# A change to a kernel

A Trainium2 kernel in raw Bass. Each change is traced through the code before it is run; then its result is given, and at the end why.

## The inputs

From the reference program:

~~~python
kernel_name = 'mk_audio_tower_d1_tok_audfeat512_r4_c4c472'
~~~

The reference program's inputs, by name, type and shape:

~~~text
x: float32 [32, 125, 23]
L0_tok_W: float32 [128, 115]
L0_tok_b: float32 [128]
L0_tok_gamma: float32 [128]
L0_tok_beta: float32 [128]
L0_attn_edge_index: int32 [2, 8192]
L0_attn_edge_attr: float32 [8192, 3]
L0_attn_q_w: float32 [128, 128]
L0_attn_q_b: float32 [128]
L0_attn_k_w: float32 [128, 128]
L0_attn_k_b: float32 [128]
L0_attn_v_w: float32 [128, 128]
L0_attn_v_b: float32 [128]
L0_attn_o_w: float32 [128, 128]
L0_attn_o_b: float32 [128]
L0_attn_eb_w: float32 [8, 3]
L0_attn_eb_b: float32 [8]
L0_ffn_Wr: float32 [128, 8]
L0_ffn_br: float32 [8]
L0_ffn_W1: float32 [8, 128, 512]
L0_ffn_b1: float32 [8, 512]
L0_ffn_W2: float32 [8, 512, 128]
L0_ffn_b2: float32 [8, 128]
~~~

## The kernel

This version passes the check below. Parts that the changes do not touch are left out, as marked.

~~~python
from contextlib import ExitStack
import numpy as np
import concourse.bass as bass
from concourse import mybir
F32 = mybir.dt.float32
BF16 = mybir.dt.bfloat16
I32 = mybir.dt.int32
ALU = mybir.AluOpType
ACT = mybir.ActivationFunctionType
AX = mybir.AxisListType
EPS = 1e-5
B, TF, DI = 32, 125, 23
CTX = 5
L = TF - CTX + 1
N = B * L
D = 128
H, HD = 8, 16
HB = 32
HG = 4
SEG = (L - 1) // 4
RUN = (SEG + CTX) * DI
CH = 4 * L
NCH = N // CH
PL = 2 * L
NP = B // 2
NEDGE = 8192
EF = NEDGE // 128
EG = 8
E, F = 8, 512
FC = F // 128
NT = (N + E * 127) // 128
RING = 12
NOROW = 8192
CAP = 4352
EARLY = 5
WX = E + D + 1
ROW = 2 * D + 2
GROUPS = tuple((b, 4) for b in range(0, B, 4))
NG = len(GROUPS)
B1 = GROUPS[EARLY - 1][0] + GROUPS[EARLY - 1][1]
NT1 = (B1 * L - E * 127 + 127) // 128
NT2 = NT - NT1
def build(nc, x, tok_W, tok_b, gamma, beta, edge_index, edge_attr, q_w, q_b, k_w, k_b, v_w, v_b, o_w, o_b,
          eb_w, eb_b, Wr, br, W1, b1, W2, b2, out):
    with ExitStack() as ctx:
        def sb(name, shape, dt=F32):
            return ctx.enter_context(nc.sbuf_tensor(name, shape, dt))
        def sem(name):
            return ctx.enter_context(nc.semaphore(name))
        region_d = nc.dram_tensor("region_d", [E * CAP, ROW], F32, kind="Internal").ap()
        psS = ctx.enter_context(nc.psum_tensor("psS", [128, 4, 512], F32))
        psO = ctx.enter_context(nc.psum_tensor("psO", [128, 512], F32))
        psU = ctx.enter_context(nc.psum_tensor("psU", [128, 512], F32))
        psB = ctx.enter_context(nc.psum_tensor("psB", [128, 2, 512], F32))
# ... lines 55 to 57 left out
        before = sb("before", [128, 128], BF16)
        ones_bf = sb("ones_bf", [128, 128], BF16)
# ... lines 60 to 129 left out
        V = sb("V", [128, 2, 2, H, HB])
        nmax = sb("nmax", [128, 128])
        PT = sb("PT", [128, 2, HG, 2, L])
# ... lines 133 to 146 left out
        picked_row = sb("picked_row", [128, 4, E])
# ... lines 148 to 167 left out
        again = sb("again", [128, NT2], BF16)
        part0 = sb("part0", [128, 1])
        mask = sb("mask", [128, NT], I32)
# ... lines 171 to 190 left out
        s_max, s_rd, s_on, s_qm, s_h1, s_sq2, s_x2 = map(sem, "s_max s_rd s_on s_qm s_h1 s_sq2 s_x2".split())
        s_kT, s_Vs, s_lg, s_sq1 = map(sem, "s_kT s_Vs s_lg s_sq1".split())
        s_exp, s_OTs, s_oT, s_h0T, s_h0k, s_xT, s_qs = map(sem, "s_exp s_OTs s_oT s_h0T s_h0k s_xT s_qs".split())
        s_v1, s_r1, s_xn, s_h0b, s_v2, s_r2 = map(sem, "s_v1 s_r1 s_xn s_h0b s_v2 s_r2".split())
        s_top = sem("s_top")
        r_oh, r_sum, r_seen, r_rank, r_pick, r_pos, r_cnt, r_chain, r_eid, r_row, r_again, r_mask, f_si = map(
            sem, "r_oh r_sum r_seen r_rank r_pick r_pos r_cnt r_chain r_eid r_row r_again r_mask f_si".split())
# ... lines 198 to 201 left out
        f_sca = [sem(f"f_sca{u}") for u in range(RING)]
        f_Xt, f_xT, f_L1, f_hA, f_hV, f_L2, f_rs, f_y = map(
            sem, "f_Xt f_xT f_L1 f_hA f_hV f_L2 f_rs f_y".split())
        f_b1, f_b1T, f_w1 = sem("f_b1"), sem("f_b1T"), sem("f_w1")
        N_CONST = 18
        PATCH_BANK = (3, 4, 5, 6, 7, 0, 3, 4)
        N_COLS, N_ROWS = 5, 4
        STEPS = B + 5
        def ranked(g):
            b0, nb = GROUPS[g]
            return b0 + nb + (5 if b0 + nb <= B - 8 else 6 if b0 + nb < B else 4)
        COUNT = ranked(EARLY - 1) + 1
        ALONG = STEPS - B
        def scatter_step(b):
            g = next(n for n, (b0, nb) in enumerate(GROUPS) if b0 <= b < b0 + nb)
            first, i = ranked(g) + 1, b - GROUPS[g][0]
            return first + (i if first < B else i // 2)
        def has(t, back, n=B):
            return 0 <= t - back < n
        def tile_out(s):
            return psB[:, 1, 0:D] if s < NT1 else (psO if s % 2 == 0 else psU)[:, 128:128 + D]
        def score_half(turned):
            return psS[0:L, :, turned * 256:turned * 256 + 256].rearrange("p j (a n) -> p j a n", a=2)[:, :, :, 0:L]
        block = ctx.enter_context(nc.Block())
        @block.sync
        def _(sp):
            sp.dma_start(edge_i[:, :, :], edge_index.rearrange("a (f p) -> f a p", p=128)).then_inc(l_edges, 16)
            sp.dma_start(tokW_sb[:, :], tok_W).then_inc(l_tokW, 16)
            for n, w in enumerate((q_w, k_w, v_w, o_w)):
                sp.dma_start(proj_in[:, n, :], w).then_inc(l_proj, 16)
            sp.dma_start(Wr_sb[:, :], Wr).then_inc(l_wr, 16)
            for n, v in enumerate((tok_b, gamma, beta, v_b, o_b)):
                sp.dma_start(col3[:, n:n + 1], v.rearrange("(p a) -> p a", a=1)).then_inc(l_cols, 16)
            sp.wait_ge(s_rowset, 4)
            for n, v in enumerate((q_b, k_b)):
                sp.dma_start(qk_row[0:1, n, :].rearrange("p (h c) -> p h c", c=HB)[:, :, 0:HD],
                             v.rearrange("(a h c) -> a h c", a=1, c=HD)).then_inc(l_qkb, 16)
            for t, v in ((br_bc, br), (ebb_bc, eb_b)):
                sp.dma_start(t[:, :], v.partition_broadcast(128)).then_inc(l_rows, 16)
            sp.dma_start(ebw_bc[:, :], eb_w.rearrange("h k -> (h k)").partition_broadcast(128)).then_inc(l_rows, 16)
            sp.dma_start(b2_bc[:, :], b2.rearrange("e d -> (e d)").partition_broadcast(128)).then_inc(l_rows, 16)
            sp.wait_ge(l_attr, 16)
            sp.dma_start(W1_sb[:, :].rearrange("d (e f) -> d e f", e=E), W1.rearrange("e d f -> d e f")).then_inc(l_ffn, 16)
            sp.dma_start(W2_sb[:, :].rearrange("h (g o) -> h g o", o=D),
                         W2.rearrange("e (c h) o -> h (e c) o", h=128)).then_inc(l_ffn, 16)
            sp.dma_start(b1_in[:, :], b1.rearrange("e (c h) -> (e c) h", h=128)).then_inc(l_ffn, 16)
            sp.wait_ge(s_pads, 2)
            sp.dma_start(region_d[0:E * CAP, :].rearrange("(e r) c -> r e c", r=CAP)[0:128, :, :],
                         pads[:, :].unsqueeze(1).to_broadcast([128, E, ROW])).then_inc(d_pads, 16)
            def first_row(s):
                return sp.value_load(row0[0:1, s:s + 1], min_val=0, max_val=E * CAP - 128)
            def load_rows(s, first):
                u = s % RING
                if s >= RING:
                    sp.wait_ge(f_sca[u], 16 * (s // RING))
                sp.dma_start(xg[:, u, :], region_d[bass.ds(first, 128), :]).then_inc(f_ld[u], 16)
            sp.wait_ge(r_row, 1)
            first = first_row(0)
            sp.wait_ge(d_early, 16 * B1)
            sp.wait_ge(d_pads, 16)
            load_rows(0, first)
            for s in range(1, NT1):
                load_rows(s, first_row(s))
            sp.wait_ge(r_row, 2)
            first = first_row(NT1)
            sp.wait_ge(d_rows, 16 * (B - B1))
            load_rows(NT1, first)
            for s in range(NT1 + 1, NT):
                load_rows(s, first_row(s))
            for u in range(RING):
                sp.wait_ge(f_sca[u], 16 * len(range(u, NT, RING)))
        @block.gpsimd
        def _(pool):
# ... lines 275 to 284 left out
            pool.memset(before[:, :], 1.0).then_inc(s_const, 1)
            pool.memset(ones_bf[:, :], 1.0).then_inc(s_const, 1)
            pool.memset(ones_e[:, :], 1.0).then_inc(s_const, 1)
            pool.memset(minus_half[:, :], -0.5).then_inc(s_const, 1)
# ... lines 289 to 332 left out
            def norm1(p):
                pool.wait_ge(s_sq1, 2 * p + 2)
                pool.tensor_scalar(var1[0:L, :], ss1[0:L, :], 1.0 / D, EPS, ALU.mult, ALU.add).then_inc(s_v1, 1)
                if p > 0:
                    pool.wait_ge(s_xn, 2 * p)
                pool.wait_ge(s_v1, p + 1)
                pool.tensor_tensor(rs1[0:L, :], var1[0:L, :], minus_half[0:L, :], ALU.pow).then_inc(s_r1, 1)
                if p > 0:
                    pool.wait_ge(s_xn_T, p)
                pool.wait_ge(s_r1, p + 1)
                pool.tensor_scalar(xn[0:L, 0, :], h0k[0:L, p % 2, 0, E:E + D], rs1[0:L, 0:1], 0.0, ALU.mult, ALU.add).then_inc(s_xn, 1)
                pool.tensor_scalar(xn[0:L, 1, :], h0k[0:L, p % 2, 1, E:E + D], rs1[0:L, 1:2], 0.0, ALU.mult, ALU.add).then_inc(s_xn, 1)
            def biased_rows(p):
                pool.wait_ge(a_ob, 1)
                pool.tensor_tensor(rows[0:L, 2 * p:2 * p + 2, 0:WX], h0k[0:L, p % 2, :, :],
                                   ob_bc[0:L, :].unsqueeze(1).to_broadcast([L, 2, WX]), ALU.add).then_inc(s_h0b, 1)
            def logits(g):
                b0, nb = GROUPS[g]
                v = b0 % 8
                if g > 1:
                    pool.wait_ge(s_top, 4 * g - 6)
                pool.wait_ge(s_r2, b0 + nb)
                pool.tensor_tensor(lg[0:L, v:v + nb, :], rows[0:L, b0:b0 + nb, 0:E],
                                   rs2[0:L, v:v + nb].unsqueeze(2).to_broadcast([L, nb, E]), ALU.mult).then_inc(s_lg, 1)
                pool.wait_ge(s_lg, 2 * g + 1)
                pool.tensor_tensor(lg[0:L, v:v + nb, :], lg[0:L, v:v + nb, :],
                                   br_bc[0:L, :].unsqueeze(1).to_broadcast([L, nb, E]), ALU.add).then_inc(s_lg, 1)
            def rstd2(b):
                c = slice(b % 4, b % 4 + 1)
                pool.wait_ge(s_sq2, b + 1)
                pool.tensor_scalar(var2[0:L, c], ss2[0:L, c], 1.0 / D, EPS, ALU.mult, ALU.add).then_inc(s_v2, 1)
                pool.wait_ge(s_v2, b + 1)
                if b >= 8:
                    pool.wait_ge(s_x2, b - 7)
                pool.tensor_tensor(rs2[0:L, b % 8:b % 8 + 1], var2[0:L, c], minus_half[0:L, 0:1], ALU.pow).then_inc(s_r2, 1)
                for g in range(NG):
                    if GROUPS[g][0] + GROUPS[g][1] == b + 1:
                        logits(g)
            def scatter_rows(b):
                g = next(n for n, (b0, nb) in enumerate(GROUPS) if b0 <= b < b0 + nb)
                pool.wait_ge(r_pos, g + 1)
                pool.wait_ge(s_x2, b + 1)
                pool.indirect_dma_start(region_d, bass.IndirectOffsetOnAxis(pos[0:L, b:b + 1], 0), rows[0:L, b, E:E + ROW], None,
                                        bounds_check=E * CAP - 1, oob_is_err=False).then_inc(d_early if b < B1 else d_rows, 16)
            def scatter_out(s):
                u = s % RING
                pool.wait_ge(f_si, s + 1)
                pool.wait_ge(f_y, s + 1)
                pool.indirect_dma_start(out, bass.IndirectOffsetOnAxis(sidx[:, s:s + 1], 0), y_out[:, u, :], None,
                                        bounds_check=N - 1, oob_is_err=False).then_inc(f_sca[u], 16)
            pool.wait_ge(s_rowid, 1)
            pool.wait_ge(l_rows, 16 * N_ROWS)
# ... lines 385 to 396 left out
                while done < B and scatter_step(done) <= t and done <= t - 8:
                    scatter_rows(done)
                    done += 1
                if t % 2 == 0 and t > 0 and p + 2 < NP:
                    norm1(p + 2)
                if has(t, 4) and t < B - 1:
                    rstd2(t - 4)
            for t in range(B, STEPS):
                if t == B + 3:
                    for b in range(done, B - 6):
                        scatter_rows(b)
                    done = B - 6
                if has(t, 4):
                    rstd2(t - 4)
                while done < B and scatter_step(done) <= t:
                    scatter_rows(done)
                    done += 1
            for b in range(done, B):
                scatter_rows(b)
            for s in range(NT):
                scatter_out(s)
        @block.scalar
        def _(act):
            act.dma_start(xs[:, :], bass.AP(x.tensor, 0, [[TF * DI, B], [SEG * DI, 4], [1, RUN]])).then_inc(l_x, 16)
            for t in range(8):
                act.wait_ge(a_xt, t + 1)
                bank = banks[PATCH_BANK[t]]
                ni = min(4, SEG - 4 * t)
                dst = patT[0:CTX * DI, :].rearrange("p (b l) -> p b l", l=L)[:, :, 0:4 * SEG] \
                    .rearrange("p b (j i) -> p i b j", i=SEG)[:, 4 * t:4 * t + ni]
# ... lines 427 to 447 left out
            def batch_norm(p):
                if p > 0:
                    act.wait_ge(s_h0, p)
                act.activation(h0T[:, :], yT[:, p * PL:(p + 1) * PL], ACT.Identity, bias=bn_ac[:, 1:2],
                               scale=bn_ac[:, 0:1]).then_inc(s_h0T, 1)
            def h0_copy(p, bank):
                act.wait_ge(s_h0, p + 1)
                if p > 1:
                    act.wait_ge(s_h0b, p - 1)
                act.activation(h0k[0:L, p % 2, :, :], bank[0:L, 0:2 * WX].rearrange("p (k d) -> p k d", k=2),
                               ACT.Identity).then_inc(s_h0k, 1)
            def xT_copy(p, bank):
                act.wait_ge(s_xn_T, p + 1)
                if p >= 2:
                    act.wait_ge(s_V, p - 1)
                act.activation(xT[:, p % 2, :], bank[:, 0:PL], ACT.Identity).then_inc(s_xT, 1)
            def q_copy(p, bank):
                act.wait_ge(s_q, p + 1)
                for g in range(2):
                    act.activation(qT[:, p % 2, g, :], bank[:, g * PL:(g + 1) * PL], ACT.Identity,
                                   bias=qk_col[:, g:g + 1], scale=0.25).then_inc(s_qs, 1)
            def v_copy(p, bank):
                act.wait_ge(s_V, p + 1)
                if p >= 2:
                    act.wait_ge(s_PV, 2 * p - 2)
                act.activation(V[0:L, p % 2, :, :, 0:HD], bank[0:L, 0:2 * D].rearrange("p (k h c) -> p k h c", k=2, c=HD),
                               ACT.Identity).then_inc(s_Vs, 1)
            tile_expert = [None, None]
            def W1_copy(s):
                e = act.value_load(eid[0:1, s:s + 1], min_val=0, max_val=E - 1)
                if s >= 2:
                    act.wait_ge(f_L1, s - 1)
                act.activation(W1_tile[:, s % 2, :], W1_sb[:, bass.ds(e * F, F)], ACT.Identity).then_inc(f_w1, 1)
                tile_expert[s % 2] = e
            def xgT_copy(s):
                act.wait_ge(f_Xt, s + 1)
                if s >= 2:
                    act.wait_ge(f_L1, s - 1)
                act.activation(xgT[:, s % 2, :], psB[:, 0, 0:128], ACT.Identity).then_inc(f_xT, 1)
            def relu(s):
                e = tile_expert[s % 2]
                act.wait_ge(f_L1, s + 1)
                if s >= 2:
                    act.wait_ge(f_L2, s - 1)
                for c in range(FC // 2):
                    ins = act.activation(hT[:, s % 2, c * 128:(c + 1) * 128], psS[:, s % 2, c * 128:(c + 1) * 128], ACT.Relu,
                                         bias=b1T[:, bass.ds(e * FC + c, 1)])
                ins.then_inc(f_hA, 1)
            def ffn_tile(s, end):
                if s + 1 < end:
                    W1_copy(s + 1)
                    xgT_copy(s + 1)
                relu(s)
# ... lines 501 to 514 left out
            def turned_copy(b):
                act.wait_ge(s_OT, b + 1)
                act.activation(oT[:, :], psO[:, 256:256 + L], ACT.Identity).then_inc(s_oT, 1)
            def exponent(b):
                act.wait_ge(s_ST, b + 1)
                if b + 1 < B:
                    act.wait_ge(s_max, b + 2)
                if b >= 2:
                    act.wait_ge(s_PV, b - 1)
                act.activation(PT[0:L, b % 2, :, :, :], score_half(1), ACT.Exp).then_inc(s_exp, 1)
            def sums_copy(b):
                act.wait_ge(s_PV, b + 1)
                act.activation(OTs[:, :, :], psO[:, 0:256].rearrange("p (a n) -> p a n", a=2)[:, :, 0:L],
                               ACT.Identity).then_inc(s_OTs, 1)
            def scaled_rows(b):
                act.wait_ge(s_r2, b + 1)
                act.activation(rows[0:L, b, WX:WX + D], rows[0:L, b, E:E + D], ACT.Identity,
                               scale=rs2[0:L, b % 8:b % 8 + 1]).then_inc(s_x2, 1)
            for t in range(B):
# ... lines 534 to 559 left out
                if t == B - 3:
                    act.wait_ge(f_b1, 1)
                    act.activation(b1T[:, :], psB[:, 1, 0:E * FC], ACT.Identity).then_inc(f_b1T, 1)
            xgT_copy(0)
            turned_copy(B - 4)
# ... lines 565 to 574 left out
                    scaled_rows(t - 5)
                xgT_copy(s + 1)
                relu(s)
                if has(t, 3):
                    turned_copy(t - 3)
                if t > B and has(t, 5):
                    scaled_rows(t - 5)
            for s in range(ALONG, NT1 - 1):
                ffn_tile(s, NT1)
            act.wait_ge(r_eid, 2)
            W1_copy(NT1)
            relu(NT1 - 1)
            xgT_copy(NT1)
            for s in range(NT1, NT):
                ffn_tile(s, NT)
        @block.vector
        def _(dve):
            links = [0]
            def link(ins, chain=a_chain, count=links):
                count[0] += 1
                ins.then_inc(chain, 1)
                dve.wait_ge(chain, count[0])
# ... lines 597 to 650 left out
            def squares1(p):
                dve.wait_ge(s_h0k, p + 1)
                if p > 0:
                    dve.wait_ge(s_v1, p)
                    dve.wait_ge(s_sq1, 2 * p)
                for k in range(2):
                    dve.scalar_tensor_tensor(out=sq1[0:L, k, :], in0=h0k[0:L, p % 2, k, E:E + D], scalar=1.0, in1=h0k[0:L, p % 2, k, E:E + D],
                                             op0=ALU.mult, op1=ALU.mult, accum_out=ss1[0:L, k:k + 1]).then_inc(s_sq1, 1)
# ... lines 659 to 675 left out
            def k_copy(p):
                dve.wait_ge(s_k, p + 1)
                if p >= 2:
                    dve.wait_ge(s_ST, 2 * p - 2)
                dve.tensor_tensor(kT[:, p % 2, :, :].rearrange("p g (k m) -> p g k m", m=L),
                                  psB[:, 0, 0:2 * PL].rearrange("p (g k m) -> p g k m", g=2, m=L),
                                  addK[:, :, :].unsqueeze(2).to_broadcast([128, 2, 2, L]), ALU.add).then_inc(s_kT, 1)
            def expert_max(g):
                b0, nb = GROUPS[g]
                v = b0 % 8
                dve.wait_ge(s_lg, 2 * g + 2)
                dve.tensor_reduce(top[0:L, 0, 0:nb], lg[0:L, v:v + nb, :], AX.X, ALU.max).then_inc(s_top, 1)
                dve.wait_ge(s_top, 4 * g + 1)
                dve.tensor_tensor(eq[0:L, 0, 0:nb, :], lg[0:L, v:v + nb, :],
                                  top[0:L, 0, 0:nb].unsqueeze(2).to_broadcast([L, nb, E]), ALU.is_equal).then_inc(s_top, 1)
            def expert_rank(g):
                b0, nb = GROUPS[g]
                dve.wait_ge(s_top, 4 * g + 2)
                dve.tensor_tensor(eq[0:L, 1, 0:nb, :], eq[0:L, 0, 0:nb, :],
                                  rank8[0:L, :].unsqueeze(1).to_broadcast([L, nb, E]), ALU.mult).then_inc(s_top, 1)
                dve.wait_ge(s_top, 4 * g + 3)
                dve.tensor_reduce(top[0:L, 1, 0:nb], eq[0:L, 1, 0:nb, :], AX.X, ALU.max).then_inc(s_top, 1)
            def expert_onehot(g):
                b0, nb = GROUPS[g]
                dve.wait_ge(s_top, 4 * g + 4)
                dve.tensor_tensor(oh_bf[0:L, b0:b0 + nb, :], rank8[0:L, :].unsqueeze(1).to_broadcast([L, nb, E]),
                                  top[0:L, 1, 0:nb].unsqueeze(2).to_broadcast([L, nb, E]), ALU.is_equal).then_inc(r_oh, 1)
            def expert_seen(g):
                b0, nb = GROUPS[g]
                dve.wait_ge(r_oh, g + 1)
                with nc.allow_low_precision("whole numbers up to 32"):
                    dve.tensor_reduce(oh_sum[0:L, :], oh_bf[0:L, b0:b0 + nb, :].rearrange("p b e -> p e b"), AX.X,
                                      ALU.add).then_inc(r_sum, 1)
                dve.wait_ge(r_sum, g + 1)
                dve.tensor_tensor(seen[0:L, g + 1, :], seen[0:L, g, :], oh_sum[0:L, :], ALU.add).then_inc(r_seen, 1)
            def rows_picked(g):
                b0, nb = GROUPS[g]
                dve.wait_ge(r_rank, g + 1)
                dve.tensor_tensor(picked_row[0:L, 0:nb, :], psO[0:L, 384:384 + nb * E].rearrange("p (b e) -> p b e", e=E),
                                  oh_bf[0:L, b0:b0 + nb, :], ALU.mult).then_inc(r_pick, 1)
            def row_places(g):
                b0, nb = GROUPS[g]
                dve.wait_ge(r_pick, g + 1)
                with nc.allow_low_precision("whole numbers"):
                    dve.tensor_reduce(pos[0:L, b0:b0 + nb], picked_row[0:L, 0:nb, :], AX.X, ALU.add).then_inc(r_pos, 1)
            rl = [0]
            def rlink(ins):
                link(ins, r_chain, rl)
            def early_tiles():
                rlink(dve.tensor_scalar(early_n[:, :], early_n[:, :], 7, None, ALU.logical_shift_right))
                rlink(dve.tensor_copy(early_f[:, 0, :], early_n[:, :]))
                rlink(dve.tensor_tensor_scan(early_f[:, 1, :], ones_e[:, :], early_f[:, 0, :], 0.0, ALU.mult, ALU.add))
                rlink(dve.tensor_scalar(early_to[:, 1:E + 1], early_f[:, 1, :], float(NT1), None, ALU.min))
                rlink(dve.tensor_tensor(early_t[:, 0:E], early_to[:, 1:E + 1], early_to[:, 0:E], ALU.subtract))
            def early_experts():
                rlink(dve.tensor_scalar(early_skip[:, :], early_t[:, 0:E], -128.0, float(CAP), ALU.mult, ALU.add))
                rlink(dve.tensor_scalar(next_row[:, :], early_t[:, 1:E + 1], 128.0, float(CAP), ALU.mult, ALU.add))
                rlink(dve.scalar_tensor_tensor(out=slot_row[:, :], in0=early_t[:, 0:1], scalar=128.0, in1=part_rows[:, :],
                                               op0=ALU.mult, op1=ALU.add))
                rlink(dve.tensor_tensor(early_past[0:1, 0, :, :], early_to[0:1, 1:E + 1].unsqueeze(1).to_broadcast([1, NT1, E]),
                                        tile_iota[0:1, :].unsqueeze(2).to_broadcast([1, NT1, E]), ALU.is_le))
            def early_rows():
                with nc.allow_low_precision("whole numbers"):
                    dve.tensor_reduce(eid[0:1, 0:NT1], early_past[0:1, 0, :, :], AX.X, ALU.add).then_inc(r_eid, 1)
                rlink(dve.tensor_tensor(early_past[0:1, 1, :, :], early_past[0:1, 0, :, :],
                                        early_skip[0:1, :].unsqueeze(1).to_broadcast([1, NT1, E]), ALU.mult))
                rlink(dve.tensor_reduce(early_at[0:1, :], early_past[0:1, 1, :, :], AX.X, ALU.add))
                dve.tensor_tensor(row0[0:1, 0:NT1], early_at[0:1, :], tile_rows[0:1, :], ALU.add).then_inc(r_row, 1)
            def finish_rows(s):
                u = s % RING
                if s >= RING:
                    dve.wait_ge(f_sca[u], 16 * (s // RING))
                dve.wait_ge(f_L2, s + 1)
                dve.wait_ge(f_rs, s + 1)
                dve.tensor_tensor(y_out[:, u, :], tile_out(s), resid[:, u, :], ALU.add).then_inc(f_y, 1)
            def tile_expert(s):
                return dve.value_load(eid[0:1, s:s + 1], min_val=0, max_val=E - 1)
            def ffn_relu(s, e):
                dve.wait_ge(f_L1, s + 1)
                if s >= 2:
                    dve.wait_ge(f_L2, s - 1)
                for c in range(FC // 2, FC):
                    ins = dve.tensor_scalar(hT[:, s % 2, c * 128:(c + 1) * 128], psS[:, 2 + s % 2, c % 2 * 128:(c % 2 + 1) * 128],
                                            b1T[:, bass.ds(e * FC + c, 1)], 0.0, ALU.add, ALU.max)
                ins.then_inc(f_hV, 1)
            def ffn_resid(s, e):
                u = s % RING
                dve.wait_ge(f_ld[u], 16 * (s // RING + 1))
                dve.tensor_tensor(sidx[:, s:s + 1], xg[:, u, ROW - 1:ROW].bitcast(I32), mask[:, s:s + 1], ALU.bitwise_or).then_inc(f_si, 1)
                dve.scalar_tensor_tensor(out=resid[:, u, :], in0=xg[:, u, 0:D], scalar=xg[:, u, D:D + 1],
                                         in1=b2_bc[:, bass.ds(e * D, D)], op0=ALU.add, op1=ALU.add).then_inc(f_rs, 1)
            def ffn_tile(s, begin):
                e = tile_expert(s)
                ffn_relu(s, e)
                ffn_resid(s, e)
                if s > begin:
                    finish_rows(s - 1)
            k_copy(0)
            def places(g):
                rows_picked(g)
                row_places(g)
                expert_seen(g)
            def experts(g):
                expert_max(g)
                expert_rank(g)
                expert_onehot(g)
            def divided(b):
                dve.wait_ge(s_bT, b + 1)
                turned = psU[0:L, 258:258 + 226].rearrange("p (a c) -> p a c", a=2)
                dve.reciprocal(rden[0:L, :].rearrange("p (a j) -> p a j", a=2), turned[:, :, HD:HD + 3 * HB + 1:HB]).then_inc(s_rd, 1)
                dve.wait_ge(s_rd, b + 1)
                for a in range(2):
                    ins = dve.tensor_tensor(on[0:L, a * HG * HD:(a + 1) * HG * HD].rearrange("p (h c) -> p h c", c=HD),
                                            psU[0:L, 258 + a * 113:258 + a * 113 + 128].rearrange("p (j c) -> p j c", c=HB)[:, :, 0:HD],
                                            rden[0:L, a * HG:(a + 1) * HG].unsqueeze(2).to_broadcast([L, HG, HD]), ALU.mult)
                ins.then_inc(s_on, 1)
            def first_sublayer(b):
                dve.wait_ge(s_h0b, b // 2 + 1)
                dve.tensor_tensor(rows[0:L, b, 0:WX], psU[0:L, 121:121 + WX], rows[0:L, b, 0:WX], ALU.add).then_inc(s_h1, 1)
                dve.wait_ge(s_h1, b + 1)
                if b >= 2:
                    dve.wait_ge(s_sq2, b - 1)
                if b >= 4:
                    dve.wait_ge(s_v2, b - 3)
                dve.scalar_tensor_tensor(out=sq2[0:L, b % 2, :], in0=rows[0:L, b, E:E + D], scalar=1.0, in1=rows[0:L, b, E:E + D],
                                         op0=ALU.mult, op1=ALU.mult, accum_out=ss2[0:L, b % 4:b % 4 + 1]).then_inc(s_sq2, 1)
            for t in range(B):
# ... lines 803 to 812 left out
                if t == COUNT:
                    dve.wait_ge(r_cnt1, 1)
                    dve.wait_ge(s_oT, t - 3)
                    rlink(dve.tensor_copy(early_n[:, :], psO[:, 416:416 + E]))
                if not even and p + 1 < NP:
                    k_copy(p + 1)
                dve.wait_ge(s_nT, t + 1)
                dve.tensor_tensor(qm[:, :, :], qT[:, p % 2, :, t % 2 * L:t % 2 * L + L],
                                  psU[:, 0:L].unsqueeze(1).to_broadcast([128, 2, L]), ALU.add).then_inc(s_qm, 1)
                if even and p + 2 < NP:
                    squares1(p + 2)
# ... lines 824 to 847 left out
            for t in range(B, STEPS):
# ... lines 849 to 856 left out
                ffn_relu(s, e)
                e_next = tile_expert(s + 1)
                for g in range(NG):
                    if ranked(g) == t < STEPS - 1:
                        places(g)
                if has(t, 4) and not has(t, 3):
                    dve.wait_ge(s_P, t - 3)
                    first_sublayer(t - 4)
                    ffn_resid(s, e)
                for g in range(NG):
                    if ranked(g) - 1 == t:
                        experts(g)
                    if ranked(g) == t == STEPS - 1:
                        places(g)
                if has(t, 3) or not has(t, 4):
                    ffn_resid(s, e)
                e = e_next
            finish_rows(ALONG - 2)
            def rest_tiles():
                dve.wait_ge(r_cnt, 1)
                counted = psU[:, 0:E]
                rlink(dve.tensor_scalar(all_t[:, :], counted, 127.0, None, ALU.add))
                dve.tensor_scalar(lim[:, 0, :], counted, -128.0, 0.0, ALU.add, ALU.max).then_inc(r_slots, 1)
                rlink(dve.tensor_scalar(all_t[:, :], all_t[:, :], 7, None, ALU.logical_shift_right))
                dve.wait_ge(r_slots, 1)
                dve.tensor_tensor(lim[:, 1, :], lim[:, 0, :], base_e[:, :], ALU.add).then_inc(r_slots, 1)
                rlink(dve.tensor_tensor(rest_t[:, 0, :], all_t[:, :], early_t[:, 0:E], ALU.subtract))
                dve.scalar_tensor_tensor(out=skip[:, :], in0=all_t[:, :], scalar=-128.0, in1=next_row[:, :],
                                         op0=ALU.mult, op1=ALU.add).then_inc(r_slots, 1)
                rlink(dve.tensor_tensor_scan(rest_t[:, 1, :], ones_e[:, :], rest_t[:, 0, :], 0.0, ALU.mult, ALU.add))
                rlink(dve.scalar_tensor_tensor(out=past[:, 0, :], in0=rest_t[:, 1, :], scalar=part0[:, 0:1], in1=ones_e[:, :],
                                               op0=ALU.is_le, op1=ALU.mult, accum_out=slot[:, 0:1]))
            def rest_rows():
                dve.wait_ge(r_slots, 3)
                dve.scalar_tensor_tensor(out=past[:, 1, :], in0=past[:, 0, :], scalar=1.0, in1=skip[:, :],
                                         op0=ALU.mult, op1=ALU.mult, accum_out=slot[:, 1:2]).then_inc(r_slots, 1)
                dve.scalar_tensor_tensor(out=past[:, 2, :], in0=expert_iota[:, :], scalar=slot[:, 0:1], in1=lim[:, 1, :],
                                         op0=ALU.is_equal, op1=ALU.mult, accum_out=slot[:, 2:3]).then_inc(r_slots, 1)
                dve.wait_ge(r_slots, 4)
                rlink(dve.tensor_tensor(slot[:, 3:4], slot[:, 1:2], slot_row[:, :], ALU.add))
                dve.tensor_scalar(place[:, 0:1], slot[:, 0:1], float(E - 1), None, ALU.min).then_inc(r_slots, 1)
                dve.wait_ge(r_slots, 5)
                rlink(dve.tensor_tensor(place[:, 1:2], slot[:, 3:4], slot[:, 2:3], ALU.min))
                dve.wait_ge(r_slots, 6)
                rlink(dve.tensor_tensor(place[:, 2:3], slot[:, 3:4], place[:, 1:2], ALU.subtract))
                dve.tensor_scalar(again[0:NT2, :], ident[0:NT2, 0:NT2], place[0:NT2, 2:3], None, ALU.mult).then_inc(r_again, 1)
            for s in range(ALONG, NT1):
                ffn_relu(s, e)
                if s + 1 < NT1:
                    e_next = tile_expert(s + 1)
                ffn_resid(s, e)
                e = e_next
                finish_rows(s - 1)
                if s == ALONG:
                    rest_tiles()
                if s == ALONG + 1:
                    rest_rows()
                if s == ALONG + 3:
                    dve.wait_ge(r_mask, 3)
                    dve.tensor_copy(row0[0:1, NT1:NT], psU[0:1, 64:64 + NT2]).then_inc(r_row, 1)
                    dve.tensor_copy(eid[0:1, NT1:NT], psU[0:1, 32:32 + NT2]).then_inc(r_eid, 1)
                    rlink(dve.tensor_scalar(mask[:, NT1:NT], psO[:, 0:NT2], part0[:, 0:1], float(NOROW), ALU.is_gt, ALU.mult))
            dve.wait_ge(r_eid, 2)
            for s in range(NT1, NT):
                ffn_tile(s, 0)
            finish_rows(NT - 1)
        @block.tensor
        def _(pe):
            def patches(t):
                if t == 5:
                    pe.wait_ge(a_wts, 1)
                if t > 5:
                    pe.wait_ge(a_pat, t - 5)
                for i in range(4 * t, min(4 * t + 4, SEG + 1)):
                    ins = pe.transpose(banks[PATCH_BANK[t]][0:CTX * DI, (i - 4 * t) * 128:(i - 4 * t + 1) * 128],
                                       xs[:, i * DI:(i + CTX) * DI], ident[:, :])
                ins.then_inc(a_xt, 1)
            def edge_bits(c):
                pe.wait_ge(a_1h, c + 1)
                for f in range(8 * c, 8 * c + 8):
                    ins = pe.matmul(banks[2][0:L, f * EG:(f + 1) * EG], target1h[:, f, :], power_bf[:, :], start=True, stop=True)
                ins.then_inc(a_bits, 1)
# ... lines 939 to 956 left out
            pe.wait_ge(l_wr, 16)
            pe.matmul(banks[1][:, 384:384 + E], idX[:, E:E + D], Wr_sb[:, :], start=True, stop=True).then_inc(a_wrc, 1)
            pe.wait_ge(l_qkb, 32)
            for n in range(4):
# ... lines 961 to 975 left out
            def transpose_h0(p, bank):
                pe.wait_ge(s_h0T, p + 1)
                for k in range(2):
                    ins = pe.matmul(bank[0:L, k * WX:(k + 1) * WX], h0T[:, k * L:(k + 1) * L], idX[:, :], start=True, stop=True)
                ins.then_inc(s_h0, 1)
            def transpose_xn(p, bank):
                pe.wait_ge(s_xn, 2 * p + 2)
                for k in range(2):
                    ins = pe.transpose(bank[:, k * L:(k + 1) * L], xn[0:L, k, :], ident[0:L, 0:L])
                ins.then_inc(s_xn_T, 1)
            def idle_product(n):
                for _ in range(n):
                    pe.matmul(banks[0][:, 0:512], ident[0:CTX * DI, :], patT[0:CTX * DI, 0:512], start=True, stop=True)
            def project(p, g, bank, w):
                pe.wait_ge(s_xT, p + 1)
                return pe.matmul(bank[:, g * PL:(g + 1) * PL], w[:, g * 128:(g + 1) * 128], xT[:, p % 2, :],
                                 start=True, stop=True)
            def values(p, bank):
                pe.wait_ge(s_xT, p + 1)
                for k in range(2):
                    ins = pe.matmul(bank[0:L, k * D:(k + 1) * D], xT[:, p % 2, k * L:(k + 1) * L], vwT[:, :],
                                    start=True, stop=True)
                ins.then_inc(s_V, 1)
            def scores(t):
                p, n0 = t // 2, t % 2 * L
                for a in range(2):
                    for j in range(HG):
                        rws = slice(j * HB, (j + 1) * HB)
                        ins = pe.matmul(psS[0:L, j, a * 128:a * 128 + L], qT[rws, p % 2, a, n0:n0 + L],
                                        kT[rws, p % 2, a, n0:n0 + L], start=True, stop=True)
                ins.then_inc(s_S, 1)
            def scores_T(t):
                p, n0 = t // 2, t % 2 * L
                for a in range(2):
                    for j in range(HG):
                        rws = slice(j * HB, (j + 1) * HB)
                        ins = pe.matmul(psS[0:L, j, 256 + a * 128:256 + a * 128 + L], kT[rws, p % 2, a, n0:n0 + L],
                                        qm[rws, a, :], start=True, stop=True)
                ins.then_inc(s_ST, 1)
# ... lines 1015 to 1019 left out
            transpose_h0(1, banks[7])
            pe.matmul(banks[4][:, 0:WX], proj_in[:, 3, :], idX[:, :], start=True, stop=True).then_inc(a_owp, 1)
            pe.wait_ge(a_vbm, 2)
            pe.wait_ge(a_owx, 1)
            pe.wait_ge(a_wts, 7)
            pe.matmul(banks[5][0:L, 256:256 + WX], vb_mat[:, 0:L], owX[:, :], start=True, stop=False)
            pe.matmul(banks[5][0:L, 256:256 + WX], ob_mat[:, 0:L], idX[:, :], start=False, stop=True).then_inc(a_vbo, 1)
            idle_product(1)
            transpose_xn(0, banks[1])
# ... lines 1029 to 1037 left out
            for g in range(2):
                ins = project(0, g, banks[7], qwT)
            ins.then_inc(s_q, 1)
            transpose_h0(2, psO)
            def rank_rows(g):
                b0, nb = GROUPS[g]
                pe.wait_ge(r_oh, g + 1)
                if g > 0:
                    pe.wait_ge(r_seen, g)
                to = psO[0:L, 384:384 + nb * E]
                pe.matmul(to, before[0:L, 0:L], oh_bf[0:L, b0:b0 + nb, :].rearrange("p b e -> p (b e)"), start=True, stop=False)
                for j in range(nb - 1):
                    pe.matmul(psO[0:L, 384 + (j + 1) * E:384 + nb * E], ones_bf[0:L, 0:L],
                              oh_bf[0:L, b0 + j, :].unsqueeze(1).to_broadcast([L, nb - 1 - j, E]), start=False, stop=False)
                pe.matmul(to, ones_bf[0:L + 1, 0:L], seen[0:L + 1, g, :].unsqueeze(1).to_broadcast([L + 1, nb, E]),
                          start=False, stop=True).then_inc(r_rank, 1)
            def transpose_rows(s):
                pe.wait_ge(f_ld[s % RING], 16 * (s // RING + 1))
                if s > 0:
                    pe.wait_ge(f_xT, s)
                pe.transpose(psB[:, 0, 0:128], xg[:, s % RING, D + 1:2 * D + 1], ident[:, :]).then_inc(f_Xt, 1)
            def tile_expert(s):
                return pe.value_load(eid[0:1, s:s + 1], min_val=0, max_val=E - 1)
            def ffn_second(s, e):
                pe.wait_ge(f_hA, s + 1)
                pe.wait_ge(f_hV, s + 1)
                if 0 < s < NT1:
                    pe.wait_ge(f_y, s)
                elif s >= NT1:
                    pe.wait_ge(f_y, s - 1)
                for c in range(FC):
                    ins = pe.matmul(tile_out(s), hT[:, s % 2, c * 128:(c + 1) * 128],
                                    W2_sb[:, bass.ds(e * F + c * D, D)], start=(c == 0), stop=(c == FC - 1))
                ins.then_inc(f_L2, 1)
            def ffn_first(s):
                pe.wait_ge(f_w1, s + 1)
                if s >= 2:
                    pe.wait_ge(f_hA, s - 1)
                    pe.wait_ge(f_hV, s - 1)
                for c in range(FC):
                    ins = pe.matmul(psS[:, c // 2 * 2 + s % 2, c % 2 * 128:(c % 2 + 1) * 128],
                                    W1_tile[:, s % 2, c * 128:(c + 1) * 128], xgT[:, s % 2, :],
                                    start=True, stop=True)
                ins.then_inc(f_L1, 1)
            def ffn_tile(s, end):
                pe.wait_ge(f_xT, s + 1)
                if s + 1 < end:
                    transpose_rows(s + 1)
                ffn_first(s)
                ffn_second(s - 1, tile_expert(s - 1))
            pe.wait_ge(s_colio, 7)
            pe.wait_ge(s_seen, 2)
            pe.wait_ge(a_addk, 1)
            pe.wait_ge(a_ob, 1)
            pe.wait_ge(s_xT, 1)
            def turn(b):
                pe.wait_ge(s_on, b + 1)
                pe.transpose(psO[:, 256:256 + L], on[0:L, :], ident[0:L, 0:L]).then_inc(s_OT, 1)
            def turn_back(b):
                pe.wait_ge(s_OTs, b + 1)
                for a in range(2):
                    ins = pe.transpose(psU[0:L, 258 + a * 113:258 + a * 113 + 128], OTs[:, a, :], ident[:, :])
                ins.then_inc(s_bT, 1)
            def output(b):
                pe.wait_ge(s_oT, b + 1)
                pe.matmul(psU[0:L, 121:121 + WX], oT[:, :], owX[:, :], start=True, stop=True).then_inc(s_P, 1)
            def weigh(b):
                pe.wait_ge(s_exp, b + 1)
                pe.wait_ge(s_Vs, b // 2 + 1)
                if b >= 2:
                    pe.wait_ge(s_oT, b - 1)
                for a in range(2):
                    for j in range(HG):
                        ins = pe.matmul(psO[j * HB:(j + 1) * HB, a * 128:a * 128 + L], V[0:L, b // 2 % 2, b % 2, a * HG + j, :],
                                        PT[0:L, b % 2, j, a, :], start=True, stop=True)
                ins.then_inc(s_PV, 1)
            for t in range(B):
# ... lines 1115 to 1126 left out
                if t == COUNT:
                    pe.wait_ge(r_seen, EARLY)
                    pe.wait_ge(s_OTs, t - 2)
                    pe.wait_ge(s_oT, t - 4)
                    pe.matmul(psO[:, 416:416 + E], ones_bf[0:L, :], seen[0:L, EARLY, :], start=True, stop=True).then_inc(r_cnt1, 1)
                if has(t, 4):
                    pe.wait_ge(s_OTs, t - 2)
                    turn(t - 4)
                if has(t, 5):
                    pe.wait_ge(s_h1, t - 4)
                if has(t, 3):
                    turn_back(t - 3)
# ... lines 1139 to 1175 left out
                if t == B - 3:
                    pe.wait_ge(l_ffn, 48)
                    pe.wait_ge(s_xT, NP)
                    pe.transpose(psB[:, 1, 0:E * FC], b1_in[:, :], ident[0:E * FC, 0:E * FC]).then_inc(f_b1, 1)
                if t == B - 1:
                    pe.wait_ge(s_kT, NP)
# ... lines 1182 to 1188 left out
            turn(B - 4)
            pe.wait_ge(s_h1, B - 4)
            pe.wait_ge(s_on, B - 3)
            turn_back(B - 3)
# ... lines 1193 to 1201 left out
            for t in range(B + 1, STEPS):
                s = t - B
                e = tile_expert(s - 1)
                if has(t, 3):
                    pe.wait_ge(s_h1, t - 4)
                    pe.wait_ge(s_on, t - 3)
                    turn_back(t - 3)
# ... lines 1209 to 1214 left out
                if has(t, 4) and not has(t, 3):
                    pe.wait_ge(s_h1, t - 4)
                    output(t - 4)
                for g in range(NG):
                    if ranked(g) == t < STEPS - 1:
                        pe.wait_ge(s_oT, t - 3)
                        pe.wait_ge(s_OTs, t - 2)
                        rank_rows(g)
                if has(t, 3) and has(t, 2):
                    pe.wait_ge(s_OTs, t - 1)
                    turn(t - 3)
                ffn_second(s - 1, e)
                if has(t, 3) and not has(t, 2):
                    for g in range(NG):
                        if B <= ranked(g) <= t:
                            pe.wait_ge(r_pick, g + 1)
                    turn(t - 3)
                if t == STEPS - 1:
                    pe.wait_ge(s_oT, B)
                    rank_rows(NG - 1)
            for s in range(ALONG, NT1):
                pe.wait_ge(f_xT, s + 1)
                if s < NT1 - 1:
                    transpose_rows(s + 1)
                ffn_first(s)
                if s == ALONG:
                    pe.wait_ge(r_seen, NG)
                    pe.wait_ge(s_h1, B)
                    pe.matmul(psU[:, 0:E], ones_bf[0:L, :], seen[0:L, NG, :], start=True, stop=True).then_inc(r_cnt, 1)
                if s == ALONG + 3:
                    pe.wait_ge(r_pos, NG)
                    pe.wait_ge(r_slots, 6)
                    pe.transpose(psU[0:1, 32:32 + NT2], place[0:NT2, 0:1], ident[0:NT2, 0:NT2]).then_inc(r_mask, 1)
                    pe.wait_ge(r_again, 1)
                    pe.transpose(psU[0:1, 64:64 + NT2], place[0:NT2, 1:2], ident[0:NT2, 0:NT2]).then_inc(r_mask, 1)
                    pe.matmul(psO[:, 0:NT2], ones_bf[0:NT2, :], again[0:NT2, :], start=True, stop=True).then_inc(r_mask, 1)
                if s == NT1 - 1:
                    transpose_rows(NT1)
                ffn_second(s - 1, tile_expert(s - 1))
            pe.wait_ge(r_eid, 2)
            for s in range(NT1, NT):
                ffn_tile(s, NT)
            ffn_second(NT - 1, tile_expert(NT - 1))
_INS = ['x', 'L0_tok_W', 'L0_tok_b', 'L0_tok_gamma', 'L0_tok_beta', 'L0_attn_edge_index', 'L0_attn_edge_attr',
        'L0_attn_q_w', 'L0_attn_q_b', 'L0_attn_k_w', 'L0_attn_k_b', 'L0_attn_v_w', 'L0_attn_v_b', 'L0_attn_o_w',
        'L0_attn_o_b', 'L0_attn_eb_w', 'L0_attn_eb_b', 'L0_ffn_Wr', 'L0_ffn_br', 'L0_ffn_W1', 'L0_ffn_b1',
        'L0_ffn_W2', 'L0_ffn_b2']
def kernel(**inputs):
    import concourse.bacc as bacc
    from concourse.bass_utils import run_bass_kernel_spmd
    nc = bacc.Bacc("TRN2", target_bir_lowering=False, num_devices=1)
    arrays, args = {}, []
    for name in _INS:
        a = np.ascontiguousarray(inputs[name])
        arrays[f"in_{name}"] = a
        args.append(nc.dram_tensor(f"in_{name}", a.shape, mybir.dt.from_np(a.dtype), kind="ExternalInput").ap())
    out = nc.dram_tensor("out_0", (N, D), F32, kind="ExternalOutput").ap()
# ... lines 1272 to 1275 left out
~~~

## The check

Each version is built for the chip and then run in the instruction-level simulator with its race detector on. The run must end, and the outputs must be finite and agree with the reference within bounds. A version can fail by a data race, a semaphore race, a deadlock, NaN or inf, wrong values, a read of memory that it has not written, or a refusal by the build. The simulator fills memory that was never written with NaN and refuses most reads of bytes that still belong to an earlier tile. The race detector takes semaphore waits and drains, with what follows from them, as order. Queue order serves between TensorE's matmuls and transposes, except in the row-tile case below; on another engine it does not order a compute instruction's write after an earlier compute instruction's read, whatever the distance. It also counts as data races, when nothing orders them, two engines on one PSUM bank and 32-partition quadrant, reads included; two matmuls from different row tiles of one tiling mode into one bank and quadrant; and two Pool instructions in which different Q7 cores both read or both write the same 16 partitions, the cores being counted from each operand's start partition. A wait on an engine's compute instruction covers its earlier compute instructions. Most reads of SBUF or PSUM bytes last written under another tensor's name are refused, padding included.

## Change 1, to the kernel above

~~~diff
--- before.py
+++ after.py
@@ -219,7 +219,7 @@
         def has(t, back, n=B):
             return 0 <= t - back < n
         def tile_out(s):
-            return psB[:, 1, 0:D] if s < NT1 else (psO if s % 2 == 0 else psU)[:, 128:128 + D]
+            return psB[:, 1, 0:D] if s < ALONG else (psO if s % 2 == 0 else psU)[:, 128:128 + D]
         def score_half(turned):
             return psS[0:L, :, turned * 256:turned * 256 + 256].rearrange("p j (a n) -> p j a n", a=2)[:, :, :, 0:L]
         block = ctx.enter_context(nc.Block())
@@ -253,7 +253,7 @@
             def load_rows(s, first):
                 u = s % RING
                 if s >= RING:
-                    sp.wait_ge(f_sca[u], 16 * (s // RING))
+                    sp.wait_ge(f_rs, s - RING + 1)
                 sp.dma_start(xg[:, u, :], region_d[bass.ds(first, 128), :]).then_inc(f_ld[u], 16)
             sp.wait_ge(r_row, 1)
             first = first_row(0)
@@ -403,9 +403,9 @@
                     rstd2(t - 4)
             for t in range(B, STEPS):
                 if t == B + 3:
-                    for b in range(done, B - 6):
+                    for b in range(done, B - 5):
                         scatter_rows(b)
-                    done = B - 6
+                    done = B - 5
                 if has(t, 4):
                     rstd2(t - 4)
                 while done < B and scatter_step(done) <= t:
@@ -414,6 +414,8 @@
             for b in range(done, B):
                 scatter_rows(b)
             for s in range(NT):
+                if s < ALONG + 2:
+                    pool.wait_ge(f_y, s + 7)
                 scatter_out(s)
         @block.scalar
         def _(act):
@@ -581,9 +583,9 @@
                     scaled_rows(t - 5)
             for s in range(ALONG, NT1 - 1):
                 ffn_tile(s, NT1)
+            relu(NT1 - 1)
             act.wait_ge(r_eid, 2)
             W1_copy(NT1)
-            relu(NT1 - 1)
             xgT_copy(NT1)
             for s in range(NT1, NT):
                 ffn_tile(s, NT)
@@ -863,15 +865,14 @@
                     dve.wait_ge(s_P, t - 3)
                     first_sublayer(t - 4)
                     ffn_resid(s, e)
-                for g in range(NG):
+                for g in range(NG - 1):
                     if ranked(g) - 1 == t:
                         experts(g)
-                    if ranked(g) == t == STEPS - 1:
-                        places(g)
                 if has(t, 3) or not has(t, 4):
                     ffn_resid(s, e)
                 e = e_next
             finish_rows(ALONG - 2)
+            experts(NG - 1)
             def rest_tiles():
                 dve.wait_ge(r_cnt, 1)
                 counted = psU[:, 0:E]
@@ -908,10 +909,14 @@
                 e = e_next
                 finish_rows(s - 1)
                 if s == ALONG:
+                    expert_seen(NG - 1)
+                    rows_picked(NG - 1)
+                    row_places(NG - 1)
+                if s == ALONG + 2:
                     rest_tiles()
-                if s == ALONG + 1:
+                if s == ALONG + 3:
                     rest_rows()
-                if s == ALONG + 3:
+                if s == ALONG + 4:
                     dve.wait_ge(r_mask, 3)
                     dve.tensor_copy(row0[0:1, NT1:NT], psU[0:1, 64:64 + NT2]).then_inc(r_row, 1)
                     dve.tensor_copy(eid[0:1, NT1:NT], psU[0:1, 32:32 + NT2]).then_inc(r_eid, 1)
@@ -1061,9 +1066,9 @@
             def ffn_second(s, e):
                 pe.wait_ge(f_hA, s + 1)
                 pe.wait_ge(f_hV, s + 1)
-                if 0 < s < NT1:
+                if 0 < s < ALONG:
                     pe.wait_ge(f_y, s)
-                elif s >= NT1:
+                elif s >= ALONG:
                     pe.wait_ge(f_y, s - 1)
                 for c in range(FC):
                     ins = pe.matmul(tile_out(s), hT[:, s % 2, c * 128:(c + 1) * 128],
@@ -1084,7 +1089,8 @@
                 if s + 1 < end:
                     transpose_rows(s + 1)
                 ffn_first(s)
-                ffn_second(s - 1, tile_expert(s - 1))
+                if s > NT1:
+                    ffn_second(s - 1, tile_expert(s - 1))
             pe.wait_ge(s_colio, 7)
             pe.wait_ge(s_seen, 2)
             pe.wait_ge(a_addk, 1)
@@ -1229,29 +1235,29 @@
                         if B <= ranked(g) <= t:
                             pe.wait_ge(r_pick, g + 1)
                     turn(t - 3)
-                if t == STEPS - 1:
-                    pe.wait_ge(s_oT, B)
-                    rank_rows(NG - 1)
+            pe.wait_ge(s_h1, B)
+            pe.wait_ge(s_oT, B)
             for s in range(ALONG, NT1):
                 pe.wait_ge(f_xT, s + 1)
                 if s < NT1 - 1:
                     transpose_rows(s + 1)
                 ffn_first(s)
-                if s == ALONG:
+                if s == ALONG + 1:
+                    rank_rows(NG - 1)
+                if s == ALONG + 2:
                     pe.wait_ge(r_seen, NG)
-                    pe.wait_ge(s_h1, B)
                     pe.matmul(psU[:, 0:E], ones_bf[0:L, :], seen[0:L, NG, :], start=True, stop=True).then_inc(r_cnt, 1)
-                if s == ALONG + 3:
+                ffn_second(s - 1, tile_expert(s - 1))
+                if s == ALONG + 4:
                     pe.wait_ge(r_pos, NG)
                     pe.wait_ge(r_slots, 6)
                     pe.transpose(psU[0:1, 32:32 + NT2], place[0:NT2, 0:1], ident[0:NT2, 0:NT2]).then_inc(r_mask, 1)
                     pe.wait_ge(r_again, 1)
                     pe.transpose(psU[0:1, 64:64 + NT2], place[0:NT2, 1:2], ident[0:NT2, 0:NT2]).then_inc(r_mask, 1)
                     pe.matmul(psO[:, 0:NT2], ones_bf[0:NT2, :], again[0:NT2, :], start=True, stop=True).then_inc(r_mask, 1)
-                if s == NT1 - 1:
-                    transpose_rows(NT1)
-                ffn_second(s - 1, tile_expert(s - 1))
+            ffn_second(NT1 - 1, tile_expert(NT1 - 1))
             pe.wait_ge(r_eid, 2)
+            transpose_rows(NT1)
             for s in range(NT1, NT):
                 ffn_tile(s, NT)
             ffn_second(NT - 1, tile_expert(NT - 1))
~~~

### Trace

1. The hunks, in order.
 - `tile_out`: the switch from `psB` bank 1 to `psO`/`psU` columns 128:256 moves from tile NT1 to tile ALONG.
 - `load_rows`: the `xg` slot reuse waits on `f_rs` instead of `f_sca[u]`.
 - Pool: one more row block (b = 26) is scattered at t = B+3, and there are added `f_y` waits before `scatter_out`.
 - Act: `relu(NT1 - 1)` goes ahead of the `r_eid` wait.
 - Vector: `experts(7)` moves after `finish_rows(ALONG - 2)`. `expert_seen`, `rows_picked` and `row_places` for group 7 move to s = ALONG. `rest_tiles`, `rest_rows` and the `row0`/`eid`/`mask` copies move to ALONG+2, +3 and +4.
 - Tensor `ffn_second`: the `f_y` bound switches at ALONG. `ffn_tile` skips the second product at s = NT1.
 - Tensor loop: `s_h1` and `s_oT` waits come first, `rank_rows(7)` is at ALONG+1, the count matmul at ALONG+2, the transposes at ALONG+4 after `ffn_second`. `ffn_second(NT1 - 1)` and `transpose_rows(NT1)` follow the loop.

2. Numbers: L = 121, N = 3872, NT = 4888 // 128 = 38, B1 = 20, NT1 = 1531 // 128 = 11, NT2 = 27, STEPS = 37, ALONG = 5, NG = 8, RING = 12. `ranked(6)` = 34 and `ranked(7)` = 36. Tiles 0 to 4 go to `psB`. Tiles 5, 7, 9 go to `psU` and 6, 8, 10 to `psO`, each tensor being one 2 KiB bank.

3. Loads. Does `sp.wait_ge(f_rs, s - RING + 1)` cover all readers of `xg[:, u]`? For s = 12 it is `f_rs` ≥ 1, the end of `ffn_resid(0)`, whose `sidx` read is earlier on Vector. The Tensor transpose of tile 0 precedes `ffn_first(0)`, and `ffn_relu(0)` waited for `f_L1`. `xg` is covered. Does `ffn_resid(12)` overwrite `resid` slot 0 safely after `finish_rows(0)`? The old chain ran through `f_sca`. Now `ffn_relu(12)` waits `f_L1` ≥ 13, and the Tensor queue before `ffn_first(12)` holds `ffn_second(10)`, which waited `f_y` ≥ 9. That orders the read of slot 0.

4. Scatters. b = 26 at t = 35 needs `r_pos` ≥ 7, given by Vector at t = 34, and `s_x2` ≥ 27. Blocks 24 and 25 needed the same `r_pos` there before, and nothing that supplies group 6 waits for the later `rstd2(31)`. For the added Pool waits, `scatter_out(0)` needs `f_y` ≥ 7 and `scatter_out(6)` needs `f_y` ≥ 13, which is `finish_rows(12)`. That one waits `f_sca[0]` ≥ 16, from scatter 0, already issued, so there is no cycle. Loads no longer wait on scatters at all.

5. Group 7 on Vector. `expert_seen(7)` now precedes `rows_picked(7)`. Is its write of `oh_sum` ordered after the read in `expert_seen(6)`? `expert_max(7)` increments `s_top` and Vector waits `s_top` ≥ 29 on it; that wait covers earlier Vector instructions. Closed. Progress: `rows_picked(7)` waits `r_rank` ≥ 8, given by Tensor at s = 6. Ahead of that Tensor needs `f_hV` ≥ 5 and `f_y` ≥ 4, both issued earlier by Vector, and Act's `xgT_copy(6)`, which comes in Act's s = 5 trip. `rank_rows(7)` needs `r_oh` 8 and `r_seen` 7, both supplied. No deadlock.

6. Banks entering the loop. The waits `s_h1` ≥ 32 and `s_oT` ≥ 32 end the attention readers of `psU` and `psO`. `r_pick` 7 was waited at t = 34. Is `ffn_second(6)` into `psO` ordered after `rows_picked(7)` reads `psO`? It waits `f_hV` ≥ 7, from `ffn_relu(6)`, later on Vector than `rows_picked(7)`. That pair is ordered.

7. Bank `psU` around the count. Tensor at s = 6 issues `ffn_second(5)` into `psU[:, 128:256]`. Vector at s = 6 reads it: `dve.tensor_tensor(y_out[:, u, :], tile_out(s), ...)` in `finish_rows(5)`, after `f_L2` ≥ 6. Tensor at s = 7 then issues `pe.matmul(psU[:, 0:E], ones_bf[0:L, :], seen[0:L, NG, :], ...)`. What holds that matmul behind the read?
 - `f_xT` ≥ 8 and `f_w1` ≥ 8 come from Act copies whose waits are on Tensor products and loads.
 - `f_ld[8]` is a first-round load without an `f_rs` wait.
 - `ffn_first(7)` waits `f_hA` and `f_hV` ≥ 6, the relus of tile 5.
 - `pe.wait_ge(r_seen, NG)` is met by `expert_seen(7)`, on Vector in trip s = 5, ahead of `finish_rows(5)` in trip 6.
 - The largest `f_y` wait so far is in `ffn_second(5)`, `f_y` ≥ 4, which covers `finish_rows(3)`. `finish_rows(5)` gives `f_y` 6.
 
 In the other direction, `finish_rows(5)` waits on Tensor only for `ffn_second(5)`, which is before the count. Nothing orders the two. They touch different columns, but the PSUM page of the Trainium skill says that collision goes by bank and 32-partition quadrant, even at disjoint columns. Both span all 128 partitions, so this is a bank conflict between Tensor and Vector.

8. The same pattern elsewhere. `rest_tiles` reads `psU[:, 0:E]` on Vector at s = 7, after `ffn_relu(7)`. Tensor's `ffn_second(7)` writes `psU` at s = 8 after `f_hV` ≥ 8 and `f_y` ≥ 6, both earlier than those reads, so this pair is also unordered. At s = 9 the `again` matmul writes `psO` after `r_again`, signalled in Vector trip 8, while `finish_rows(8)` reads `psO` in trip 9: also open. The `psU` transposes at s = 9 are behind `finish_rows(7)`, since `r_slots` 6 comes from `rest_rows` after it. Then `ffn_second(9)` at s = 10 waits `f_hV` ≥ 10 and `f_y` ≥ 8, both before Vector's `row0`/`eid` copies from `psU` in trip 9: open too.

9. The end. Act `relu(10)` before `r_eid` needs only `f_L1` 11. Tensor issues `ffn_second(10)`, waits `r_eid` 2, then `transpose_rows(11)`; Act's `xgT_copy(11)` follows. `ffn_tile(11)` skips tile 10 and tile 11's second product comes at s = 12. The counts agree and no cycle appears.

10. Weighing: no deadlock, illegal operand or unwritten read was found. Several PSUM pairs lack any semaphore order, the earliest being the count matmul against `finish_rows(5)` in `psU`. The old code kept tiles 5 to 10 in `psB`, where these pairs could not meet. The lines left out precede this region and can hardly order these pairs, as all the waits between them are printed. The forecast is a data race reported on a PSUM bank.

Verdict before the run: it fails with a data race (chance of passing: 4 in 100).

### Result

The version failed with a data race.

~~~text
PsumBankConflict: PSUM bank conflict (core 0): DVE READ(psU) and the earlier PE WRITE(psU) both use PSUM bank 5, partitions 0-31, and nothing orders them: the earlier instruction is PE instruction #1319 and engine DVE is only synchronized with PE instructions through #1313.
Prior Instruction I-8105 :  PE Matmult wait:S[r_seen]>=8 out=[dt.float32@psU_set:[[512, 128], [1, 8]]] in=[dt.bfloat16@seen_set+64:[[72, 121], [1, 8]], dt.bfloat16@ones_bf_set:[[128, 121], [1, 128]]] start_tensor_calc=True stop_tensor_calc=True tile_size=(128, 128) tile_position=(0, 0)  update:S[r_cnt]++1
Current Instruction I-4597 : DVE TensorTensor wait:S[f_rs]>=6 out=[dt.float32@y_out_set+640:[[1536, 128], [1, 128]]] in=[dt.float32@psU_set+128:[[512, 128], [1, 128]], dt.float32@resid_set+640:[[1536, 128], [1, 128]]] op=AluOpType.add  update:S[f_y]++1
~~~

## Trying a fix

Step 7 found this fault. PE #1319 is the count matmul, I-8105, waiting only `r_seen` ≥ 8. DVE I-4597 is `finish_rows(5)`, synchronised through #1313. All four open pairs need waits on Tensor before its writes; the double-bank tile output can stay.

~~~diff
--- before.py
+++ after.py
@@ -1247,5 +1247,10 @@
                 if s == ALONG + 2:
                     pe.wait_ge(r_seen, NG)
+                    pe.wait_ge(f_y, s - 1)
                     pe.matmul(psU[:, 0:E], ones_bf[0:L, :], seen[0:L, NG, :], start=True, stop=True).then_inc(r_cnt, 1)
+                if s == ALONG + 3:
+                    pe.wait_ge(r_slots, 1)
+                if s == ALONG + 5:
+                    pe.wait_ge(r_eid, 2)
                 ffn_second(s - 1, tile_expert(s - 1))
                 if s == ALONG + 4:
@@ -1254,4 +1259,5 @@
                     pe.transpose(psU[0:1, 32:32 + NT2], place[0:NT2, 0:1], ident[0:NT2, 0:NT2]).then_inc(r_mask, 1)
                     pe.wait_ge(r_again, 1)
+                    pe.wait_ge(f_y, s)
                     pe.transpose(psU[0:1, 64:64 + NT2], place[0:NT2, 1:2], ident[0:NT2, 0:NT2]).then_inc(r_mask, 1)
                     pe.matmul(psO[:, 0:NT2], ones_bf[0:NT2, :], again[0:NT2, :], start=True, stop=True).then_inc(r_mask, 1)
~~~

`f_y` ≥ 6 puts the count after `finish_rows(5)`, `r_slots` ≥ 1 puts product 7 after both count reads, `f_y` ≥ 9 puts the `again` matmul after `finish_rows(8)`, and `r_eid` ≥ 2 puts product 9 after the `psU` copies. The new risk is a deadlock, but each signal comes from Vector work that needs only earlier Tensor instructions, and Act's `relu(10)` needs none of them. A second race hidden by the first remains possible; a pass is likely. Chance of passing: 86 in 100.

The patched version passed the check.

The run confirms that the patched version, which was not run on a chip, passes with the four waits together; none was tested alone. They cure the fault and keep the split tile outputs, but give up overlap of products 7 and 9 and the count and `again` matmuls with Vector reads. "Act's `relu(10)` needs none of them" is false: its `f_L1` ≥ 11 comes behind all but `r_eid`. "needs only earlier Tensor instructions" is false too: `ffn_resid` waits `f_ld`.

## Why change 1 failed

Before the change, every tile below NT1 went to `psB[:, 1, 0:D]`, so no `finish_rows` of tiles 5 to 10 read a bank that also took the count or the `again` product, and the second product of each of these tiles waited for the previous tile's `f_y`.

The deciding rule, in the check, is one bank and quadrant. The Trainium skill's PSUM page says such an overlap raises `PSUM_COLLISION` and spoils reads even at disjoint columns, so a run on a chip can return wrong data (not run).

The trace in hindsight. The forecast was right, by the real cause. Step 7 decided it.

Step 9 is false in "needs only `f_L1` 11": `relu(10)` also waits `f_L2` ≥ 9, from `ffn_second(8)`. That product is issued earlier, so the conclusion stands. Step 4's "Loads no longer wait on scatters at all" is true only of direct waits on `scatter_out`: the loads still wait on `d_early` and `d_rows`, which `scatter_rows` raises; the absence of a cycle is not affected.

Step 8's three further pairs hold against the code. The message names none of them, and no run tested them singly. The patched version puts a wait on each: `r_slots` ≥ 1, `f_y` ≥ 9 and `r_eid` ≥ 2.

Step 10 leaned on left-out lines only lightly. The failing result settles just the step 7 pair.

To carry over. When matmul outputs move to another PSUM bank, list every user of that bank and quadrant on another engine, whatever its columns, and find for each pair a wait that covers the actual reader: here `r_seen` was signalled a trip before `finish_rows(5)`.
